# A change to a kernel

A Trainium2 kernel in raw Bass. Each change is traced through the code before it is run; then its result is given, and at the end why.

## The inputs

The reference program's inputs, by name, type and shape:

~~~text
x: float32 [3327, 256]
adj: float32 [3327, 3327]
L0_gnn_W: float32 [512, 256]
L0_gnn_a_w: float32 [256]
L0_gnn_a_b: float32 []
L0_gnn_fc_w: float32 [256, 256]
L0_gnn_fc_b: float32 [256]
L0_ffn_router_w: float32 [64, 256]
L0_ffn_w1: float32 [1024, 256]
L0_ffn_b1: float32 [1024]
L0_ffn_w2: float32 [256, 1024]
L0_ffn_b2: float32 [256]
L1_gnn_W_neigh: float32 [256, 256]
L1_gnn_b_neigh: float32 [256]
L1_gnn_W_self: float32 [256, 256]
L1_gnn_b_self: float32 [256]
L1_ffn_Wg: float32 [256, 8]
L1_ffn_bg: float32 [8]
L1_ffn_W1: float32 [8, 256, 1024]
L1_ffn_b1: float32 [8, 1024]
L1_ffn_W2: float32 [8, 512, 256]
L1_ffn_b2: float32 [8, 256]
~~~

## The kernel

This version passes the check below. Parts that the changes do not touch are left out, as marked.

~~~python
from contextlib import ExitStack
import concourse.bass as bass
from concourse import mybir
ALU = mybir.AluOpType
ACT = mybir.ActivationFunctionType
AX_X = mybir.AxisListType.X
F32 = mybir.dt.float32
F16 = mybir.dt.float16
BF16 = mybir.dt.bfloat16
F8 = mybir.dt.float8e4
I32 = mybir.dt.int32
ds = bass.ds
P = 128
N = 3327
T = -(-N // P)
NP = T * P
D = 256
KD = D // P
EPS = 1e-5
ALPHA = 0.2
FAR = float(2 ** 53)
EDGE_SCALE = float(2 ** 126)
H_SCALE = float(2 ** 11)
P_SCALE = float(2 ** 15)
assert T % 2 == 0 and NP - N < P
def wait(eng, sem, value):
    if not (isinstance(value, int) and value <= 0):
        eng.wait_ge(sem, value)
def steps(eng, body, first, last, total):
    for t in range(first):
        body(t, t % 2)
    with eng.Fori(first, last - 1, 2) as i:
# ... lines 33 to 36 left out
def pairs(eng, body):
    body(0)
    with eng.Fori(2, T - 1, 2) as t:
        body(t)
def semaphores(nc, ctx):
    made = []
    def make(name):
        made.append(nc.alloc_semaphore(name))
        return made[-1]
# ... lines 46 to 48 left out
    ctx.callback(give_back)
    return make
def settled(eng, passed, *waits):
    for sem, count in waits:
# ... lines 53 to 95 stand in the diff
        sem = semaphores(nc, ctx)
        X, H, S1, S2row, ident = t["X"], t["H"], t["S1"], t["S2row"], t["ident"]
        WT = sb("WT", [P, KD, 2 * D])
        awb = sb("awb", [P, KD, P])
# ... lines 100 to 112 stand in the diff
        block = ctx.enter_context(nc.Block())
        xv = dram["x"].rearrange("(t p) d -> p t d", p=P)
# ... lines 115 to 128 stand in the diff
            pe.wait_ge(w_in, 64)
            for k in range(KD):
                mm = nc.tensor.matmul(psU[:, :], awb[:, k, :], WT[:, k, :], start=(k == 0), stop=(k == KD - 1))
            mm.then_inc(u_done, 1)
            pe.wait_ge(ones_set, 1)
            for n, (a, b) in enumerate(chunks):
                pe.wait_ge(diag_done, b)
                wait(pe, row_copied, n - 1)
                nc.tensor.matmul(psR[:, n % 2, 0:(b - a) * P], ones[:, :],
                                 diag[:, a:b, :].rearrange("p t j -> p (t j)"),
                                 start=True, stop=True).then_inc(row_done, 1)
        @block.scalar
# ... lines 141 to 155 stand in the diff
                nc.scalar.copy(S2row[:, a * P:b * P], psR[:, n % 2, 0:(b - a) * P]).then_inc(row_copied, 1)
# ... lines 157 to 179 stand in the diff
                    nc.vector.tensor_scalar(S1[:, ds(i + u, 1)], s12[u][:, 0:1], ab[:, 0:1], None,
                                            ALU.add).then_inc(s1_done, 1)
                    nc.vector.tensor_scalar(diag[:, i + u, :], ident[:, :], s12[u][:, 1:2], None,
                                            ALU.mult).then_inc(diag_done, 1)
            pairs(dve, tile_pair)
TG = [(0, 8), (8, 16), (16, 24), (24, T)]
NG = len(TG)
def graph_attention(nc, t, dram):
# ... lines 188 to 198 stand in the diff
        fcb = sb("fcb", [P, D])
        big = sb("big", [P, 1])
        rowmax = [sb(f"rowmax{u}", [P, 1]) for u in range(2)]
        shifted = [sb(f"shifted{u}", [P, 1]) for u in range(2)]
        leaky = [sb(f"leaky{u}", [P, 1]) for u in range(2)]
        straight = [sb(f"straight{u}", [P, 1]) for u in range(2)]
        sloped = [sb(f"sloped{u}", [P, 1]) for u in range(2)]
# ... lines 206 to 211 left out
        ps = lambda n, s: ctx.enter_context(nc.psum_tensor(n, s, F32))
        psT = [ps(f"psT{u}", [P, 8 * P]) for u in range(2)]
# ... lines 214 to 217 left out
        w_in, pad_set, mask_waits = sem("b_w"), sem("b_pad"), sem("b_mask_waits")
        mask_ready, masked_ready, small, shift_ready = sem("b_mask"), sem("b_masked"), sem("b_small"), sem("b_shift")
        straight_ready, sloped_ready = sem("b_straight"), sem("b_sloped")
        probs_ready, turned, hi_ready, lo_ready = (sem("b_probs"), sem("b_turned"),
                                                                sem("b_hi"), sem("b_lo"))
        acc_ready, scale_ready, agg_part, agg_ready = sem("b_acc"), sem("b_scale"), sem("b_part"), sem("b_agg")
        agg_turned, aggT_ready, fc_ready, x_part, x_ready = (sem("b_aggt"), sem("b_aggT"), sem("b_fc"), sem("b_xp"),
# ... lines 225 to 231 stand in the diff
        def _(sp):
            sp.dma_start(fcw[:, :, :], dram["fcw"].rearrange("(k p) n -> p k n", p=P)).then_inc(w_in, 16)
            sp.dma_start(fcb[:, :], dram["fcb"]).then_inc(w_in, 16)
            def load(t, u):
                if live(t):
                    wait(sp, mask_ready, t - 1)
                    sp.dma_start(adjf[u][:, :], adjv[t, :, :]).then_inc(adj_in[u], 16)
            steps(sp, load, FIRST, LAST, T)
            sp.wait_ge(w_in, 32)
        @block.scalar
        def _(act):
            def hi(t, u, g):
                a, b = TG[g]
                act.wait_ge(turned, NG * t + g + 1)
                if g == 0:
                    wait(act, acc_ready, t - 1)
                nc.scalar.activation(PThi[u][:, a * P:b * P], psT[g % 2][:, 0:(b - a) * P], ACT.Copy,
                                     scale=P_SCALE).then_inc(hi_ready, 1)
            def no_edge(t, u):
                act.wait_ge(adj_in[u], 8 * (t - u) + 16)
                wait(act, masked_ready, t - 1)
                nc.scalar.activation(bias[u][:, 0:N], adjf[u][:, 0:N], ACT.Relu, bias=big[:, :],
# ... lines 254 to 289 stand in the diff
            nc.vector.memset(big[:, :], FAR).then_inc(pad_set, 1)
# ... lines 291 to 298 stand in the diff
                                        ALU.add).then_inc(small, 1)
                dve.wait_ge(small, 2 * t + 1)
                nc.vector.scalar_tensor_tensor(leaky[u][:, :], shifted[u][:, :], ALPHA, shifted[u][:, :],
                                               ALU.mult, ALU.max).then_inc(small, 1)
                dve.wait_ge(small, 2 * t + 2)
                nc.vector.tensor_tensor(straight[u][:, :], S1[:, ds(t, 1)], leaky[u][:, :],
                                        ALU.subtract).then_inc(shift_ready, 1)
                nc.vector.scalar_tensor_tensor(sloped[u][:, :], S1[:, ds(t, 1)], ALPHA, leaky[u][:, :], ALU.mult,
# ... lines 307 to 313 stand in the diff
                dve.wait_ge(hi_ready, NG * t + g + 1)
                nc.vector.scalar_tensor_tensor(PTlo[u][:, a * P:b * P], psT[g % 2][:, 0:(b - a) * P], P_SCALE,
                                               PThi[u][:, a * P:b * P], ALU.mult, ALU.subtract).then_inc(lo_ready, 1)
            def row_scale(t, u):
                dve.wait_ge(probs_ready, t + 1)
                nc.vector.reciprocal(rtotal[u][:, :], total[u][:, :]).then_inc(scale_ready, 1)
                dve.wait_ge(scale_ready, 2 * t + 1)
                nc.vector.tensor_scalar(rscale[u][:, :], rtotal[u][:, :], 1.0 / (H_SCALE * P_SCALE), None,
                                        ALU.mult).then_inc(scale_ready, 1)
            def aggregate(t, u):
# ... lines 324 to 326 left out
                nc.vector.tensor_scalar(part[:, :], acc[u][:, 0:D], rscale[u][:, :], None,
                                        ALU.mult).then_inc(agg_part, 1)
                dve.wait_ge(agg_part, t + 1)
                nc.vector.scalar_tensor_tensor(agg[u][:, :], acc[u][:, D:2 * D], rscale[u][:, :], part[:, :],
                                               ALU.mult, ALU.add).then_inc(agg_ready, 1)
            def residual(t, u):
                dve.wait_ge(fc_ready, t + 1)
# ... lines 334 to 358 stand in the diff
            steps(dve, iteration, FIRST, LAST, TOTAL)
        @block.tensor
        def _(pe):
            def turn(t, u, g):
                a, b = TG[g]
                if g == 0:
                    pe.wait_ge(probs_ready, t + 1)
                wait(pe, hi_ready, NG * t + g - 1)
                wait(pe, lo_ready, NG * t + g - 1)
                for j in range(a, b):
                    mm = nc.tensor.transpose(psT[g % 2][:, (j - a) * P:(j - a + 1) * P],
                                             probs[u][:, j * P:(j + 1) * P], ident[:, :])
                mm.then_inc(turned, 1)
            def products(t, u, g):
                a, b = TG[g]
                pe.wait_ge(lo_ready, NG * t + g + 1)
                if g == 0:
                    wait(pe, agg_ready, t - 1)
                for j in range(a, b):
                    high = (acc[u][:, :], PThi[u][:, j * P:(j + 1) * P], H[:, j, 0:2 * D])
                    low = (acc[u][:, 0:D], PTlo[u][:, j * P:(j + 1) * P], H[:, j, 0:D])
                    for n, (to, left, right) in enumerate((low, high) if j == T - 1 else (high, low)):
                        mm = nc.tensor.matmul(to, left, right, start=(j == 0 and n == 0), stop=(j == T - 1 and n == 1),
# ... lines 382 to 384 left out
            def iteration(t, u):
# ... lines 386 to 390 left out
                if live(t - 2):
                    pe.wait_ge(agg_ready, t - 1)
                    wait(pe, aggT_ready, t - 2)
                    for k in range(KD):
                        mm = nc.tensor.transpose(psA[:, k * P:(k + 1) * P], agg[u][:, k * P:(k + 1) * P], ident[:, :])
# ... lines 396 to 400 left out
                if live(t - 2):
                    pe.wait_ge(aggT_ready, t - 1)
                    wait(pe, x_part, t - 2)
                    for k in range(KD):
                        mm = nc.tensor.matmul(psF[:, 0:D], aggT[u][:, k, :], fcw[:, k, :], start=(k == 0),
                                              stop=(k == KD - 1))
                    mm.then_inc(fc_ready, 1)
# ... lines 408 to 413 left out
            pe.wait_ge(w_in, 32)
            pe.wait_ge(pad_set, 3)
            steps(pe, iteration, FIRST, LAST, TOTAL)
def normalised_projection(nc, t, name, w_dram, width, out, bias=None, HT=None, H=None, rows=None, preload=None):
    with ExitStack() as ctx:
# ... lines 419 to 425 stand in the diff
        psO = [ctx.enter_context(nc.psum_tensor(f"{name}_psO{u}", [P, 512], F32)) for u in range(2)]
        w_in, turned, hT_ready, copied, projected, out_ready = (sem("w"), sem("turned"), sem("hT"), sem("copied"),
                                                                sem("projected"), sem("out"))
        hi_ready, lo_ready, rows_ready, bias_ready = sem("hi"), sem("lo"), sem("rows"), sem("bias")
        if bias is not None:
            bias_sb = ctx.enter_context(nc.sbuf_tensor(name + "_bias", [P, 2, width], F32))
        block = ctx.enter_context(nc.Block())
        loads = 1 + len(bias or ())
        @block.sync
        def _(sp):
            sp.dma_start(W[:, :, :], w_dram.rearrange("(k p) n -> p k n", p=P)).then_inc(w_in, 16)
            if preload is not None:
                preload(sp)
            if bias is not None:
                for n, b in enumerate(bias):
                    sp.dma_start(bias_sb[:, n, :], b).then_inc(w_in, 16)
            sp.wait_ge(w_in, 16 * loads)
        @block.scalar
# ... lines 444 to 456 stand in the diff
                    wait(act, projected, i + u - 1)
                    nc.scalar.copy(hT[u][:, :, :].rearrange("p k n -> p (k n)"), psT[u][:, 0:D]).then_inc(hT_ready, 1)
# ... lines 459 to 473 stand in the diff
                    pe.wait_ge(hT_ready, i + u + 1)
                    wait(pe, out_ready, i + u - 1)
                    for k in range(KD):
                        mm = nc.tensor.matmul(psO[u][:, 0:width], hT[u][:, k, :], W[:, k, :], start=(k == 0),
                                              stop=(k == KD - 1))
                    mm.then_inc(projected, 1)
            pe.wait_ge(w_in, 16 * loads)
# ... lines 481 to 499 stand in the diff
                        nc.vector.tensor_tensor(out[:, i + u, :], psO[u][:, 0:width], bias_sb[:, 0, :],
# ... lines 501 to 520 stand in the diff
    def __init__(self, nc, ctx, name, E):
        sb = lambda n, s, d=F32: ctx.enter_context(nc.sbuf_tensor(f"{name}_{n}", s, d))
        self.nc, self.E = nc, E
        self.descending = sb("descending", [P, T, E])
        self.score = sb("score", [P, T, E])
        self.rest = sb("rest", [P, T, E])
        self.rank = sb("rank", [P, T])
        self.best = [sb(f"best{k}", [P, T]) for k in range(2)]
        self.one_hot = [sb(f"one_hot{k}", [P, T, E]) for k in range(2)]
    def steps(self, step, logits):
        nc, E, v = self.nc, self.E, self.nc.vector
        full = [P, T, E]
        for k in range(2):
            src = logits if k == 0 else self.rest
            step(v.tensor_reduce(self.best[k][:, :], src[:, :, :], AX_X, ALU.max))
            step(v.tensor_tensor(self.score[:, :, :], src[:, :, :], wide(self.best[k][:, :], full), ALU.is_equal))
            step(v.tensor_tensor(self.score[:, :, :], self.score[:, :, :], self.descending[:, :, :], ALU.mult))
            step(v.tensor_reduce(self.rank[:, :], self.score[:, :, :], AX_X, ALU.max))
            step(v.tensor_tensor(self.one_hot[k][:, :, :], self.score[:, :, :], wide(self.rank[:, :], full),
                                 ALU.is_equal))
            if k == 0:
                step(v.scalar_tensor_tensor(self.rest[:, :, :], self.one_hot[0][:, :, :], -FAR * FAR,
# ... lines 543 to 547 left out
CH = 256
# ... lines 549 to 551 left out
def capacity_ffn(nc, t, dram):
    with ExitStack() as ctx:
        sb = lambda n, s, d=F32: ctx.enter_context(nc.sbuf_tensor(n, s, d))
        sem = semaphores(nc, ctx)
        X, HT, L = t["X"], t["HT"], t["L0"]
# ... lines 557 to 560 left out
        G = [sb(f"G{u}", [P, MF, CH]) for u in range(2)]
# ... lines 562 to 564 left out
        before = sb("before", [P, T, E0])
# ... lines 566 to 570 left out
        ps = lambda n, s: ctx.enter_context(nc.psum_tensor(n, s, F32))
        psH = [ps(f"psH{u}", [P, 512]) for u in range(2)]
        psY = [ps(f"psY{u}", [P, 512]) for u in range(2)]
        psC = ps("psC", [P, RC, 512])
        w_in, r_in = sem("c_w"), sem("c_r")
# ... lines 576 to 581 stand in the diff
        W = T * E0 // RC
        @block.sync
        def _(sp):
            sp.dma_start(top.descending[:, :, :], dram["desc0"]).then_inc(r_in, 16)
            sp.dma_start(tri[:, :], dram["tri"]).then_inc(r_in, 16)
            sp.dma_start(ones[:, :], dram["ones"]).then_inc(r_in, 16)
            sp.dma_start(w1[:, :, :], dram["w1T"].rearrange("(k p) n -> p k n", p=P)).then_inc(w_in, 16)
            sp.dma_start(w2[:, :, :], dram["w2T"].rearrange("(k p) n -> p k n", p=P)).then_inc(w_in, 16)
            sp.dma_start(b1[:, :], dram["b1c"]).then_inc(w_in, 16)
            sp.dma_start(b2[:, :], dram["b2"]).then_inc(w_in, 16)
# ... lines 592 to 596 left out
            sp.wait_ge(w_in, 64)
        @block.tensor
        def _(pe):
            def hidden_part(c, u, m):
# ... lines 601 to 603 left out
                for k in range(KD):
                    mm = nc.tensor.matmul(psH[b % 2][:, (m % 2) * CH:(m % 2 + 1) * CH], w1[:, k, m * P:(m + 1) * P],
                                          HT[:, k, ds(c * CH, CH)], start=(k == 0), stop=(k == KD - 1))
                mm.then_inc(hidden, 1)
            def output_part(c, u, s):
                pe.wait_ge(active, MF * (c + 1))
                wait(pe, y_copied, 2 * c + s - 1)
                for m in range(MF):
                    mm = nc.tensor.matmul(psY[s][:, 0:D], G[u][:, m, s * P:(s + 1) * P], w2[:, m, :],
# ... lines 613 to 628 left out
            for stationary in (tri, ones):
                if stationary is ones:
                    pe.wait_ge(before_ready, 1)
                for c in range(RC):
                    flat = chosen[:, :, :].rearrange("p t e -> p (t e)")
                    mm = nc.tensor.matmul(psC[:, c, 0:W], stationary[:, :], flat[:, c * W:(c + 1) * W],
# ... lines 635 to 642 left out
        def _(act):
            def iteration(c, u):
                for m in range(MF):
# ... lines 646 to 648 left out
                    nc.scalar.activation(G[u][:, m, :], psH[m // 2 % 2][:, (m % 2) * CH:(m % 2 + 1) * CH], ACT.Gelu,
                                         bias=b1[:, m:m + 1]).then_inc(active, 1)
# ... lines 651 to 670 left out
        def _(dve):
# ... lines 672 to 685 left out
            step(v.tensor_tensor(share[1][:, :], e2[:, :], share[0][:, :], ALU.mult))
# ... lines 687 to 692 left out
            while reach < T:
                step(v.tensor_copy(b[:, 0:reach, :], a[:, 0:reach, :]))
                step(v.tensor_tensor(b[:, reach:T, :], a[:, reach:T, :], a[:, 0:T - reach, :], ALU.add))
                a, b, reach = b, a, 2 * reach
            step(v.tensor_tensor(before[:, 1:T, :], before[:, 1:T, :], a[:, 0:T - 1, :], ALU.add))
            for k in range(2):
                step(v.tensor_tensor(top.score[:, :, :], before[:, :, :], top.one_hot[k][:, :, :], ALU.mult))
                step(v.tensor_reduce(held[:, :], top.score[:, :, :], AX_X, ALU.add))
                step(v.scalar_tensor_tensor(share[k][:, :], held[:, :], float(CAP), share[k][:, :], ALU.is_lt,
                                            ALU.mult))
            step(v.tensor_tensor(gate[:, :], share[0][:, :], share[1][:, :], ALU.add))
            dve.wait_ge(w_in, 64)
            with dve.Fori(0, T) as i:
                dve.wait_ge(y_copied, i + 1)
                v.tensor_tensor(Y[:, i, :], Y[:, i, :], b2[:, :], ALU.add).then_inc(biased, 1)
# ... lines 708 to 718 stand in the diff
        degree = [sb(f"degree{u}", [P, 1]) for u in range(2)]
        rdegree = [sb(f"rdegree{u}", [P, 1]) for u in range(2)]
        agg = [sb(f"mean{u}", [P, D]) for u in range(2)]
        aggT = [sb(f"meanT{u}", [P, KD, P]) for u in range(2)]
        out = [sb(f"summed{u}", [P, D]) for u in range(2)]
        ps = lambda n: ctx.enter_context(nc.psum_tensor(n, [P, 512], F32))
        acc = [ps(f"sum{u}") for u in range(2)]
# ... lines 726 to 728 left out
        w_in, half_ready, ones_set = sem("d_w"), sem("d_half"), sem("d_ones")
        acc_ready, deg_ready, rdeg_ready, agg_ready = sem("d_acc"), sem("d_deg"), sem("d_rdeg"), sem("d_agg")
        turned, aggT_ready, proj_ready, out_ready, x_ready = (sem("d_turned"), sem("d_aggT"), sem("d_proj"),
# ... lines 732 to 734 left out
        FIRST, LAST, TOTAL = 4, T - 2, T + 2
        def live(t):
            return not isinstance(t, int) or 0 <= t < T
        @block.sync
        def _(sp):
            sp.dma_start(Wn[:, :, :], dram["WnT"].rearrange("(k p) n -> p k n", p=P)).then_inc(w_in, 16)
# ... lines 741 to 746 left out
        def _(act):
# ... lines 748 to 759 left out
        def _(pe):
            def products(t, u):
                pe.wait_ge(half_ready, t + 1)
                wait(pe, agg_ready, t - 1)
                for j in range(T):
# ... lines 765 to 767 left out
                    mm = nc.tensor.matmul(acc[u][:, 0:D], left, H[:, j, D + 2:2 * D + 2], start=False, stop=(j == T - 1),
                                          skip_group_check=True)
                mm.then_inc(acc_ready, 1)
            def iteration(t, u):
                if live(t - 1):
                    pe.wait_ge(agg_ready, t)
                    wait(pe, aggT_ready, t - 2)
                    for k in range(KD):
                        mm = nc.tensor.transpose(psA[1 - u][:, k * P:(k + 1) * P], agg[1 - u][:, k * P:(k + 1) * P],
                                                 ident[:, :])
                    mm.then_inc(turned, 1)
                if live(t - 2):
                    pe.wait_ge(aggT_ready, t - 1)
                    wait(pe, out_ready, t - 3)
                    for k in range(KD):
                        mm = nc.tensor.matmul(psF[u][:, 0:D], aggT[u][:, k, :], Wn[:, k, :], start=(k == 0),
# ... lines 784 to 791 left out
            steps(pe, whole, FIRST, LAST, TOTAL)
        @block.vector
        def _(dve):
            v = nc.vector
            v.memset(H[:, :, D:D + 1], 1.0).then_inc(ones_set, 1)
            def aggregate(t, u):
                dve.wait_ge(acc_ready, t + 1)
                v.tensor_scalar(degree[u][:, :], acc[u][:, D:D + 1], EPS, None, ALU.add).then_inc(deg_ready, 1)
                dve.wait_ge(deg_ready, t + 1)
                v.reciprocal(rdegree[u][:, :], degree[u][:, :]).then_inc(rdeg_ready, 1)
                dve.wait_ge(rdeg_ready, t + 1)
                wait(dve, turned, t - 1)
                v.tensor_scalar(agg[u][:, :], acc[u][:, 0:D], rdegree[u][:, :], 1.0 / H_SCALE, ALU.mult,
                                ALU.mult).then_inc(agg_ready, 1)
            def residual(t, u):
                dve.wait_ge(proj_ready, t + 1)
                wait(dve, x_ready, t - 1)
# ... lines 809 to 814 stand in the diff
                if live(t - 2):
                    residual(t - 2, u)
            steps(dve, iteration, FIRST, LAST, TOTAL)
# ... lines 818 to 820 left out
NS = (2 * NP - E1) // P + E1
assert NS * P >= 2 * NP
def dispatch(nc, t, dram):
    with ExitStack() as ctx:
        sb = lambda n, s, d=F32: ctx.enter_context(nc.sbuf_tensor(n, s, d))
        sem = semaphores(nc, ctx)
        L, rows, slots, share, expert = t["L1"], t["rows"], t["slots"], t["share"], t["expert"]
# ... lines 828 to 830 left out
        before = sb("before1", full)
# ... lines 832 to 837 left out
        passed = sb("passed", [P, NS, E1])
# ... lines 839 to 843 left out
        gap, grown, denominator = sb("gap", [P, T]), sb("odds", [P, T]), sb("denominator", [P, T])
        psC = ctx.enter_context(nc.psum_tensor("psC1", [P, 2, 512], F32))
        c_in, chain, chosen_ready, counted, gap_ready, grown_ready = (sem("e_in"), sem("e_chain"), sem("e_chosen"),
# ... lines 847 to 850 left out
        def _(sp):
# ... lines 852 to 856 left out
        def _(pe):
# ... lines 858 to 864 left out
        def _(act):
# ... lines 866 to 868 left out
        def _(dve):
# ... lines 870 to 921 left out
def expert_ffn(nc, t, dram):
    with ExitStack() as ctx:
        sb = lambda n, s, d=F32: ctx.enter_context(nc.sbuf_tensor(n, s, d))
        sem = semaphores(nc, ctx)
        W1, W2, expert, ident = t["W1"], t["W2"], t["expert"], t["ident"]
# ... lines 927 to 935 left out
        ps = lambda n, w: ctx.enter_context(nc.psum_tensor(n, [P, w], F32))
# ... lines 937 to 940 left out
        x_in = [sem(f"f_x{u}") for u in range(2)]
# ... lines 942 to 948 left out
        FIRST, LAST, TOTAL = 4, NS - 3 + (NS - 1) % 2, NS + 3
        def live(s):
            return not isinstance(s, int) or 0 <= s < NS
# ... lines 952 to 1027 left out
        def _(dve):
# ... lines 1029 to 1046 left out
def combine_and_store(nc, t, dram, out):
    with ExitStack() as ctx:
        sem = semaphores(nc, ctx)
        X, slots, share = t["X"], t["slots"], t["share"]
# ... lines 1051 to 1056 left out
        def _(pool):
# ... lines 1058 to 1063 left out
        def _(dve):
            for n in range(T):
# ... lines 1066 to 1068 left out
                for k in range(2):
                    nc.vector.scalar_tensor_tensor(X[:, n, :], results[:, n, k, :], share[k][:, n:n + 1], X[:, n, :],
                                                   ALU.mult, ALU.add).then_inc(added if k == 0 else done, 1)
# ... lines 1072 to 1074 left out
        def _(sp):
            for n in range(T):
                sp.wait_ge(done, n + 1)
                rows = min(P, N - n * P)
                sp.dma_start(out[n * P:n * P + rows, :], X[0:rows, n, :]).then_inc(stored, 16)
            sp.wait_ge(stored, 16 * T)
# ... lines 1081 to 1087 stand in the diff
            sa = lambda n, s, d=F32: att.enter_context(nc.sbuf_tensor(n, s, d))
            t["S1"] = sa("S1", [P, T])
            t["S2row"] = sa("S2row", [P, NP])
            attention_scores(nc, t, dram)
            graph_attention(nc, t, dram)
        with ExitStack() as ffn:
            t["HT"] = ffn.enter_context(nc.sbuf_tensor("HT", [P, KD, NP], F32))
            t["L0"] = ffn.enter_context(nc.sbuf_tensor("L0", [P, T, E0], F32))
            normalised_projection(nc, t, "r0p", dram["rwT"], E0, t["L0"], HT=t["HT"])
            capacity_ffn(nc, t, dram)
        with ExitStack() as agg:
            t["own"] = agg.enter_context(nc.sbuf_tensor("own", [P, T, D], F32))
            normalised_projection(nc, t, "self", dram["WsT"], D, t["own"], bias=(dram["b_self"], dram["b_neigh"]), H=t["H"])
# ... lines 1101 to 1107 left out
        with ExitStack() as experts:
            t["W1"] = experts.enter_context(nc.sbuf_tensor("W1", [P, E1, KD, 2 * F1], F32))
            t["W2"] = experts.enter_context(nc.sbuf_tensor("W2", [P, E1, KF, D], F32))
            with ExitStack() as route:
                t["rows"] = route.enter_context(nc.sbuf_tensor("rows", [P, T, D], F32))
                t["L1"] = route.enter_context(nc.sbuf_tensor("L1", [P, T, E1], F32))
# ... lines 1114 to 1121 left out
def kernel(**inputs):
# ... lines 1123 to 1163 left out
    dram = {k: nc.dram_tensor(k + "_dram", v.shape, mybir.dt.from_np(v.dtype), kind="ExternalInput").ap()
            for k, v in arrays.items()}
    for name in ("slot_rows", "slot_out"):
        dram[name] = nc.dram_tensor(name, (NS * P, D), F32, kind="Internal").ap()
# ... lines 1168 to 1171 left out
~~~

## The check

Each version is built for the chip and then run in the instruction-level simulator with its race detector on. The run must end, and the outputs must be finite and agree with the reference within bounds. A version can fail by a data race, a semaphore race, a deadlock, NaN or inf, wrong values, a read of memory that it has not written, or a refusal by the build. The simulator fills memory that was never written with NaN and refuses most reads of bytes that still belong to an earlier tile.

## Change 1, to the kernel above

~~~diff
--- before.py
+++ after.py
@@ -53,43 +53,43 @@
         wait(eng, sem, count)
     eng.sem_inc(passed, 1)
 class RowNorm:
-    def __init__(self, nc, ctx, make, name, X):
-        sb = lambda n, s: ctx.enter_context(nc.sbuf_tensor(f"{name}_{n}", s, F32))
-        sem = lambda n: make(f"{name}_{n}")
-        self.nc, self.X = nc, X
-        self.x = [sb(f"x{u}", [P, D]) for u in range(2)]
-        self.h = [sb(f"h{u}", [P, D]) for u in range(2)]
-        self.stats = [sb(f"stats{u}", [P, 6]) for u in range(2)]
-        self.mv = [sb(f"mv{u}", [P, 2]) for u in range(2)]
-        self.var = [sb(f"var{u}", [P, 1]) for u in range(2)]
-        self.std = [sb(f"std{u}", [P, 1]) for u in range(2)]
-        self.rstd = [sb(f"rstd{u}", [P, 1]) for u in range(2)]
-        self.passed = sem("passed")
-        self.staged, self.stats_done, self.mv_done = sem("staged"), sem("stats_done"), sem("mv_done")
-        self.var_done, self.std_done, self.rstd_done, self.h_done = (sem("var_done"), sem("std_done"),
-                                                                     sem("rstd_done"), sem("h_done"))
-    def stage(self, act, t, u):
-        wait(act, self.h_done, t - 1)
-        self.nc.scalar.copy(self.x[u][:, :], self.X[:, t, :]).then_inc(self.staged, 1)
-    def deviation(self, act, t, u):
-        act.wait_ge(self.var_done, t + 1)
-        self.nc.scalar.activation(self.std[u][:, :], self.var[u][:, :], ACT.Sqrt).then_inc(self.std_done, 1)
-    def variance(self, dve, t, u):
-        dve.wait_ge(self.staged, t + 1)
-        self.nc.vector.bn_stats(self.stats[u][:, :], self.x[u][:, :]).then_inc(self.stats_done, 1)
-        settled(dve, self.passed, (self.stats_done, t + 1))
-        self.nc.vector.bn_aggr(self.mv[u][:, :], self.stats[u][:, :]).then_inc(self.mv_done, 1)
-        dve.wait_ge(self.mv_done, t + 1)
-        self.nc.vector.tensor_scalar(self.var[u][:, :], self.mv[u][:, 1:2], EPS, None,
-                                     ALU.add).then_inc(self.var_done, 1)
-    def normalise(self, dve, t, u, others):
-        dve.wait_ge(self.std_done, t + 1)
-        self.nc.vector.reciprocal(self.rstd[u][:, :], self.std[u][:, :]).then_inc(self.rstd_done, 1)
-        dve.wait_ge(self.rstd_done, t + 1)
-        for sem in others:
-            wait(dve, sem, t - 1)
-        self.nc.vector.tensor_scalar(self.h[u][:, :], self.x[u][:, :], self.mv[u][:, 0:1], self.rstd[u][:, :],
-                                     ALU.subtract, ALU.mult).then_inc(self.h_done, 1)
+    def __init__(self, nc, ctx, make, name, stats):
+        sb = lambda n: ctx.enter_context(nc.sbuf_tensor(f"{name}_{n}", [P, T], F32))
+        self.nc, self.stats = nc, stats
+        self.sum, self.mean, self.gap, self.gap2, self.m2, self.var_in, self.var, self.std, self.rstd = (
+            sb(n) for n in ("sum", "mean", "gap", "gap2", "m2", "var_in", "var", "std", "rstd"))
+        self.chain, self.var_done, self.std_done = (make(f"{name}_{n}") for n in ("chain", "var_done", "std_done"))
+    def deviation(self, act):
+        act.wait_ge(self.var_done, 1)
+        self.nc.scalar.activation(self.std[:, :], self.var[:, :], ACT.Sqrt).then_inc(self.std_done, 1)
+    def finish(self, dve):
+        v = self.nc.vector
+        step = Chain(dve, self.chain)
+        even, odd = (lambda n: self.stats[:, :, n]), (lambda n: self.stats[:, :, 3 + n])
+        v.tensor_tensor(self.sum[:, :], even(1), odd(1), ALU.add).then_inc(self.chain, 1)
+        v.tensor_tensor(self.gap[:, :], even(1), odd(1), ALU.subtract).then_inc(self.chain, 1)
+        v.tensor_tensor(self.m2[:, :], even(2), odd(2), ALU.add).then_inc(self.chain, 1)
+        step.count = 3
+        dve.wait_ge(self.chain, 3)
+        v.tensor_scalar(self.mean[:, :], self.sum[:, :], 0.5, None, ALU.mult).then_inc(self.chain, 1)
+        v.tensor_tensor(self.gap2[:, :], self.gap[:, :], self.gap[:, :], ALU.mult).then_inc(self.chain, 1)
+        v.tensor_scalar(self.var_in[:, :], self.m2[:, :], 1.0 / D, EPS, ALU.mult, ALU.add).then_inc(self.chain, 1)
+        step.count = 6
+        dve.wait_ge(self.chain, 6)
+        v.scalar_tensor_tensor(self.var[:, :], self.gap2[:, :], 0.25, self.var_in[:, :], ALU.mult,
+                               ALU.add).then_inc(self.var_done, 1)
+        dve.wait_ge(self.std_done, 1)
+        step(v.reciprocal(self.rstd[:, :], self.std[:, :]))
+    def normalise(self, h, rows, t):
+        return self.nc.vector.tensor_scalar(h, rows, self.mean[:, ds(t, 1)], self.rstd[:, ds(t, 1)],
+                                            ALU.subtract, ALU.mult)
+class Chain:
+    def __init__(self, eng, sem):
+        self.eng, self.sem, self.count = eng, sem, 0
+    def __call__(self, instruction):
+        self.count += 1
+        instruction.then_inc(self.sem, 1)
+        self.eng.wait_ge(self.sem, self.count)
 def attention_scores(nc, t, dram):
     with ExitStack() as ctx:
         sb = lambda n, s, d=F32: ctx.enter_context(nc.sbuf_tensor(n, s, d))
@@ -100,13 +100,16 @@
         ab = sb("ab", [P, 1])
         ones = sb("ones", [P, P])
         U = sb("U", [P, 2 * D])
-        norm = RowNorm(nc, ctx, sem, "ln0", X)
+        norm = RowNorm(nc, ctx, sem, "ln0", t["stats"])
+        h = [sb(f"h{u}", [P, D]) for u in range(2)]
         s12 = [sb(f"s12_{u}", [P, 2]) for u in range(2)]
         junk = sb("junk_a", [P, 4, D])
         diag = sb("diag", [P, T, P])
         psU = ctx.enter_context(nc.psum_tensor("psU", [P, 2 * D], F32))
         psR = ctx.enter_context(nc.psum_tensor("psR", [P, 2, 512], F32))
-        x_in, w_in = sem("x_in"), sem("aw_in")
+        XG = [(0, 7), (7, 14), (14, 20), (20, T)]
+        x_in = [sem(f"x_in{n}") for n in range(len(XG))]
+        w_in, h_done, stats_done = sem("aw_in"), sem("a_h"), sem("a_stats")
         u_done, u_copied, ones_set, s1_done = sem("u_done"), sem("u_copied"), sem("ones_set"), sem("a_s1")
         hi_done, lo_done, s_done, diag_done = sem("a_hi"), sem("a_lo"), sem("a_s"), sem("a_diag")
         row_done, row_copied = sem("a_row"), sem("a_rowcp")
@@ -115,14 +118,14 @@
         chunks = [(c, min(c + 4, T)) for c in range(0, T, 4)]
         @block.sync
         def _(sp):
-            for n in range(2):
-                half = T // 2
-                sp.dma_start(X[:, n * half:(n + 1) * half, :], xv[:, n * half:(n + 1) * half, :]).then_inc(x_in, 16)
+            for n, (a, b) in enumerate(XG):
+                sp.dma_start(X[:, a:b, :], xv[:, a:b, :]).then_inc(x_in[n], 16)
             sp.dma_start(WT[:, :, :], dram["WT"].rearrange("(k p) n -> p k n", p=P)).then_inc(w_in, 16)
             sp.dma_start(awb[:, :, :], dram["awb"]).then_inc(w_in, 16)
             sp.dma_start(ab[:, :], dram["ab"]).then_inc(w_in, 16)
             sp.dma_start(ident[:, :], dram["ident"]).then_inc(w_in, 16)
-            sp.wait_ge(x_in, 32)
+            for n in range(len(XG)):
+                sp.wait_ge(x_in[n], 16)
             sp.wait_ge(w_in, 64)
         @block.tensor
         def _(pe):
@@ -141,15 +144,11 @@
         def _(act):
             act.wait_ge(u_done, 1)
             nc.scalar.copy(U[:, :], psU[:, :]).then_inc(u_copied, 1)
-            act.wait_ge(x_in, 32)
+            norm.deviation(act)
             def tile_pair(i):
                 for u in range(2):
-                    norm.stage(act, i + u, u)
-                for u in range(2):
-                    norm.deviation(act, i + u, u)
-                for u in range(2):
-                    act.wait_ge(norm.h_done, i + u + 1)
-                    nc.scalar.activation(H[:, i + u, 0:D], norm.h[u][:, :], ACT.Copy, scale=H_SCALE).then_inc(hi_done, 1)
+                    act.wait_ge(h_done, i + u + 1)
+                    nc.scalar.activation(H[:, i + u, 0:D], h[u][:, :], ACT.Copy, scale=H_SCALE).then_inc(hi_done, 1)
             pairs(act, tile_pair)
             for n, (a, b) in enumerate(chunks):
                 act.wait_ge(row_done, n + 1)
@@ -157,23 +156,29 @@
         @block.vector
         def _(dve):
             nc.vector.memset(ones[:, :], 1.0).then_inc(ones_set, 1)
+            for n, (a, b) in enumerate(XG):
+                dve.wait_ge(x_in[n], 16)
+                for i in range(a, b):
+                    nc.vector.bn_stats(t["stats"][:, i, :], X[:, i, :]).then_inc(stats_done, 1)
+            dve.wait_ge(stats_done, T)
+            norm.finish(dve)
             dve.wait_ge(u_copied, 1)
             dve.wait_ge(w_in, 64)
             def tile_pair(i):
                 for u in range(2):
-                    norm.variance(dve, i + u, u)
-                for u in range(2):
-                    norm.normalise(dve, i + u, u, [])
-                for u in range(2):
-                    dve.wait_ge(norm.h_done, i + u + 1)
                     wait(dve, s_done, 2 * (i + u) - 2)
-                    nc.vector.tensor_tensor_reduce(junk[:, 2 * u, :], norm.h[u][:, :], U[:, 0:D], 1.0, 0.0, ALU.mult,
+                    wait(dve, lo_done, i + u - 1)
+                    norm.normalise(h[u][:, :], X[:, i + u, :], i + u).then_inc(h_done, 1)
+                for u in range(2):
+                    dve.wait_ge(h_done, i + u + 1)
+                    wait(dve, s_done, 2 * (i + u) - 2)
+                    nc.vector.tensor_tensor_reduce(junk[:, 2 * u, :], h[u][:, :], U[:, 0:D], 1.0, 0.0, ALU.mult,
                                                    ALU.add, s12[u][:, 0:1]).then_inc(s_done, 1)
-                    nc.vector.tensor_tensor_reduce(junk[:, 2 * u + 1, :], norm.h[u][:, :], U[:, D:2 * D], 1.0, 0.0, ALU.mult,
+                    nc.vector.tensor_tensor_reduce(junk[:, 2 * u + 1, :], h[u][:, :], U[:, D:2 * D], 1.0, 0.0, ALU.mult,
                                                    ALU.add, s12[u][:, 1:2]).then_inc(s_done, 1)
                 for u in range(2):
                     dve.wait_ge(hi_done, i + u + 1)
-                    nc.vector.scalar_tensor_tensor(H[:, i + u, D:2 * D], norm.h[u][:, :], H_SCALE, H[:, i + u, 0:D],
+                    nc.vector.scalar_tensor_tensor(H[:, i + u, D:2 * D], h[u][:, :], H_SCALE, H[:, i + u, 0:D],
                                                    ALU.mult, ALU.subtract).then_inc(lo_done, 1)
                 for u in range(2):
                     dve.wait_ge(s_done, 2 * (i + u + 1))
@@ -188,11 +193,12 @@
     with ExitStack() as ctx:
         sb = lambda n, s, d=F32: ctx.enter_context(nc.sbuf_tensor(n, s, d))
         sem = semaphores(nc, ctx)
-        X, H, S1, S2row, ident = t["X"], t["H"], t["S1"], t["S2row"], t["ident"]
+        X, H, S1, S2row, ident, stats = t["X"], t["H"], t["S1"], t["S2row"], t["ident"], t["stats"]
+        stats_done = sem("b_stats")
         adjf = [sb(f"adjf{u}", [P, NP]) for u in range(2)]
         bias = [sb(f"maskbias{u}", [P, NP], BF16) for u in range(2)]
+        score = [sb(f"score{u}", [P, NP]) for u in range(2)]
         probs = [sb(f"probs{u}", [P, NP]) for u in range(2)]
-        grown = [sb(f"grown{u}", [P, NP]) for u in range(2)]
         PThi = [sb(f"PThi{u}", [P, NP], F16) for u in range(2)]
         PTlo = [sb(f"PTlo{u}", [P, NP], F16) for u in range(2)]
         fcw = sb("fcw", [P, KD, D])
@@ -225,7 +231,7 @@
                                                              sem("b_x"))
         block = ctx.enter_context(nc.Block())
         adjv = dram["adj"].rearrange("(t p) j -> t p j", p=P)
-        FIRST, LAST, TOTAL = 4, T - 2, T + 2
+        FIRST, LAST, TOTAL = 4, T - 4, T + 2
         def live(t):
             return not isinstance(t, int) or 0 <= t < T
         @block.sync
@@ -254,36 +260,37 @@
                                      scale=-EDGE_SCALE).then_inc(mask_ready, 1)
             def straight_exp(t, u):
                 act.wait_ge(shift_ready, 2 * t + 2)
-                wait(act, probs_ready, t - 1)
-                nc.scalar.activation(grown[u][:, 0:N], probs[u][:, 0:N], ACT.Exp,
+                wait(act, turned, NG * (t - 1))
+                nc.scalar.activation(probs[u][:, 0:N], score[u][:, 0:N], ACT.Exp,
                                      bias=straight[u][:, :]).then_inc(straight_ready, 1)
             def sloped_exp(t, u):
                 act.wait_ge(straight_ready, t + 1)
-                nc.scalar.activation(probs[u][:, 0:N], probs[u][:, 0:N], ACT.Exp, bias=sloped[u][:, :],
+                nc.scalar.activation(score[u][:, 0:N], score[u][:, 0:N], ACT.Exp, bias=sloped[u][:, :],
                                      scale=ALPHA).then_inc(sloped_ready, 1)
             def iteration(t, u):
                 if live(t):
                     hi(t, u, 0)
                     hi(t, u, 1)
+                if live(t + 1):
+                    straight_exp(t + 1, 1 - u)
+                if live(t):
+                    hi(t, u, 2)
                 if live(t - 2):
                     act.wait_ge(agg_turned, t - 1)
                     wait(act, fc_ready, t - 3)
                     nc.scalar.copy(aggT[u][:, :, :].rearrange("p k n -> p (k n)"), psA[:, 0:D]).then_inc(aggT_ready, 1)
-                if live(t + 1):
-                    straight_exp(t + 1, 1 - u)
-                if live(t + 2):
-                    no_edge(t + 2, u)
                 if live(t):
-                    hi(t, u, 2)
+                    hi(t, u, 3)
                 if live(t + 1):
                     sloped_exp(t + 1, 1 - u)
-                if live(t):
-                    hi(t, u, 3)
+                if live(t + 3):
+                    no_edge(t + 3, 1 - u)
             act.wait_ge(pad_set, 3)
             no_edge(0, 0)
             no_edge(1, 1)
             straight_exp(0, 0)
             sloped_exp(0, 0)
+            no_edge(2, 0)
             steps(act, iteration, FIRST, LAST, TOTAL)
         @block.vector
         def _(dve):
@@ -291,8 +298,8 @@
             for u in range(2):
                 nc.vector.memset(probs[u][:, N:NP], 0.0).then_inc(pad_set, 1)
             def masked(t, u):
-                settled(dve, mask_waits, (mask_ready, t + 1), (turned, NG * (t - 1)))
-                nc.vector.tensor_tensor_reduce(probs[u][:, 0:N], S2row[:, 0:N], bias[u][:, 0:N], 1.0, -2 * FAR,
+                settled(dve, mask_waits, (mask_ready, t + 1), (probs_ready, t - 1))
+                nc.vector.tensor_tensor_reduce(score[u][:, 0:N], S2row[:, 0:N], bias[u][:, 0:N], 1.0, -2 * FAR,
                                                ALU.subtract, ALU.max, rowmax[u][:, :]).then_inc(masked_ready, 1)
                 dve.wait_ge(masked_ready, t + 1)
                 nc.vector.tensor_tensor(shifted[u][:, :], rowmax[u][:, :], S1[:, ds(t, 1)],
@@ -307,7 +314,7 @@
                                                ALU.subtract).then_inc(shift_ready, 1)
             def combine(t, u):
                 dve.wait_ge(sloped_ready, t + 1)
-                nc.vector.scalar_tensor_tensor(probs[u][:, 0:N], grown[u][:, 0:N], 1.0, probs[u][:, 0:N], ALU.mult,
+                nc.vector.scalar_tensor_tensor(probs[u][:, 0:N], score[u][:, 0:N], 1.0, probs[u][:, 0:N], ALU.mult,
                                                ALU.max, accum_out=total[u][:, :]).then_inc(probs_ready, 1)
             def lo(t, u, g):
                 a, b = TG[g]
@@ -334,25 +341,26 @@
                 nc.vector.tensor_tensor(X[:, t, :], psF[:, 0:D], X[:, t, :], ALU.add).then_inc(x_part, 1)
                 dve.wait_ge(x_part, t + 1)
                 nc.vector.tensor_tensor(X[:, t, :], X[:, t, :], fcb[:, :], ALU.add).then_inc(x_ready, 1)
+                dve.wait_ge(x_ready, t + 1)
+                nc.vector.bn_stats(stats[:, t, :], X[:, t, :]).then_inc(stats_done, 1)
             def iteration(t, u):
                 if live(t):
                     lo(t, u, 0)
                     lo(t, u, 1)
-                if live(t + 1):
-                    masked(t + 1, 1 - u)
+                if live(t + 2):
+                    masked(t + 2, u)
                 if live(t):
                     lo(t, u, 2)
-                if live(t + 1):
-                    combine(t + 1, 1 - u)
-                if live(t):
                     lo(t, u, 3)
                 if live(t - 1):
                     aggregate(t - 1, 1 - u)
-                if live(t + 1):
-                    row_scale(t + 1, 1 - u)
                 if live(t - 2):
                     residual(t - 2, u)
+                if live(t + 1):
+                    combine(t + 1, 1 - u)
+                    row_scale(t + 1, 1 - u)
             masked(0, 0)
+            masked(1, 1)
             combine(0, 0)
             row_scale(0, 0)
             dve.wait_ge(w_in, 32)
@@ -419,7 +427,9 @@
         make = semaphores(nc, ctx)
         sem = lambda n: make(f"{name}_{n}")
         X, ident = t["X"], t["ident"]
-        norm = RowNorm(nc, ctx, make, name + "_ln", X)
+        norm = RowNorm(nc, ctx, make, name + "_ln", t["stats"])
+        h = [ctx.enter_context(nc.sbuf_tensor(f"{name}_h{u}", [P, D], F32)) for u in range(2)]
+        h_done = sem("h_done")
         W = ctx.enter_context(nc.sbuf_tensor(name + "_W", [P, KD, width], F32))
         hT = [ctx.enter_context(nc.sbuf_tensor(f"{name}_hT{u}", [P, KD, P], F32)) for u in range(2)]
         psT = [ctx.enter_context(nc.psum_tensor(f"{name}_psT{u}", [P, 512], F32)) for u in range(2)]
@@ -444,13 +454,9 @@
         def _(act):
             def tile_pair(i):
                 for u in range(2):
-                    norm.stage(act, i + u, u)
-                for u in range(2):
-                    norm.deviation(act, i + u, u)
-                for u in range(2):
                     if H is not None:
-                        act.wait_ge(norm.h_done, i + u + 1)
-                        nc.scalar.activation(H[:, i + u, 0:D], norm.h[u][:, :], ACT.Copy,
+                        act.wait_ge(h_done, i + u + 1)
+                        nc.scalar.activation(H[:, i + u, 0:D], h[u][:, :], ACT.Copy,
                                              scale=H_SCALE).then_inc(hi_ready, 1)
                 for u in range(2):
                     act.wait_ge(turned, i + u + 1)
@@ -459,15 +465,16 @@
                     if HT is not None:
                         nc.scalar.copy(HT[:, :, ds((i + u) * P, P)],
                                        psT[u][:, 0:D].rearrange("p (k n) -> p k n", k=KD)).then_inc(copied, 1)
+            norm.deviation(act)
             pairs(act, tile_pair)
         @block.tensor
         def _(pe):
             def tile_pair(i):
                 for u in range(2):
-                    pe.wait_ge(norm.h_done, i + u + 1)
+                    pe.wait_ge(h_done, i + u + 1)
                     wait(pe, copied if HT is not None else hT_ready, i + u - 1)
                     for k in range(KD):
-                        mm = nc.tensor.transpose(psT[u][:, k * P:(k + 1) * P], norm.h[u][:, k * P:(k + 1) * P],
+                        mm = nc.tensor.transpose(psT[u][:, k * P:(k + 1) * P], h[u][:, k * P:(k + 1) * P],
                                                  ident[:, :])
                     mm.then_inc(turned, 1)
                 for u in range(2):
@@ -481,19 +488,23 @@
             pairs(pe, tile_pair)
         @block.vector
         def _(dve):
-            def tile_pair(i):
-                for u in range(2):
-                    norm.variance(dve, i + u, u)
-                for u in range(2):
-                    norm.normalise(dve, i + u, u, [turned])
+            def produce(i):
+                for u in range(2):
+                    wait(dve, turned, i + u - 1)
+                    if H is not None:
+                        wait(dve, lo_ready, i + u - 1)
+                    if rows is not None:
+                        wait(dve, rows_ready, i + u - 1)
+                    norm.normalise(h[u][:, :], X[:, i + u, :], i + u).then_inc(h_done, 1)
                 for u in range(2):
                     if H is not None:
                         dve.wait_ge(hi_ready, i + u + 1)
-                        nc.vector.scalar_tensor_tensor(H[:, i + u, D + 2:2 * D + 2], norm.h[u][:, :], H_SCALE,
+                        nc.vector.scalar_tensor_tensor(H[:, i + u, D + 2:2 * D + 2], h[u][:, :], H_SCALE,
                                                        H[:, i + u, 0:D], ALU.mult, ALU.subtract).then_inc(lo_ready, 1)
                     if rows is not None:
-                        dve.wait_ge(norm.h_done, i + u + 1)
-                        nc.vector.tensor_copy(rows[:, i + u, :], norm.h[u][:, :]).then_inc(rows_ready, 1)
+                        dve.wait_ge(h_done, i + u + 1)
+                        nc.vector.tensor_copy(rows[:, i + u, :], h[u][:, :]).then_inc(rows_ready, 1)
+            def collect(i):
                 for u in range(2):
                     dve.wait_ge(projected, i + u + 1)
                     if bias is not None:
@@ -501,20 +512,18 @@
                                                 ALU.add).then_inc(out_ready, 1)
                     else:
                         nc.vector.tensor_copy(out[:, i + u, :], psO[u][:, 0:width]).then_inc(out_ready, 1)
+            norm.finish(dve)
             if bias is not None:
                 dve.wait_ge(w_in, 16 * loads)
                 if len(bias) == 2:
                     nc.vector.tensor_tensor(bias_sb[:, 0, :], bias_sb[:, 0, :], bias_sb[:, 1, :],
                                             ALU.add).then_inc(bias_ready, 1)
                     dve.wait_ge(bias_ready, 1)
-            pairs(dve, tile_pair)
-class Chain:
-    def __init__(self, eng, sem):
-        self.eng, self.sem, self.count = eng, sem, 0
-    def __call__(self, instruction):
-        self.count += 1
-        instruction.then_inc(self.sem, 1)
-        self.eng.wait_ge(self.sem, self.count)
+            produce(0)
+            with dve.Fori(2, T - 1, 2) as i:
+                produce(i)
+                collect(i - 2)
+            collect(T - 2)
 def wide(ap, shape):
     return ap.unsqueeze(2).to_broadcast(shape)
 class TopTwo:
@@ -576,6 +585,7 @@
         hidden, active, y_done, y_copied = sem("c_hidden"), sem("c_active"), sem("c_y"), sem("c_ycp")
         chain, chosen_ready, counted, before_ready, exp_in, exp_out = (sem("c_chain"), sem("c_chosen"), sem("c_counted"),
                                                                sem("c_before"), sem("c_expin"), sem("c_expout"))
+        stats_done = sem("c_stats")
         biased, x_ready, zero_set, zeroed = sem("c_biased"), sem("c_x"), sem("c_zero"), sem("c_zeroed")
         zero = sb("zero", [P, D])
         block = ctx.enter_context(nc.Block())
@@ -708,11 +718,14 @@
                 dve.wait_ge(biased, i + 1)
                 v.scalar_tensor_tensor(X[:, i, :], Y[:, i, :], gate[:, ds(i, 1)], X[:, i, :], ALU.mult,
                                        ALU.add).then_inc(x_ready, 1)
+                dve.wait_ge(x_ready, i + 1)
+                v.bn_stats(t["stats"][:, i, :], X[:, i, :]).then_inc(stats_done, 1)
 def mean_aggregation(nc, t, dram):
     with ExitStack() as ctx:
         sb = lambda n, s, d=F32: ctx.enter_context(nc.sbuf_tensor(n, s, d))
         sem = semaphores(nc, ctx)
-        X, H, own, ident = t["X"], t["H"], t["own"], t["ident"]
+        X, H, own, ident, stats = t["X"], t["H"], t["own"], t["ident"], t["stats"]
+        stats_done = sem("d_stats")
         adjf = [sb(f"adjTf{u}", [P, NP]) for u in range(2)]
         adjh = [sb(f"adjTh{u}", [P, NP], F16) for u in range(2)]
         Wn = sb("Wn", [P, KD, D])
@@ -809,6 +822,8 @@
                 v.tensor_tensor(out[u][:, :], psF[u][:, 0:D], own[:, t, :], ALU.add).then_inc(out_ready, 1)
                 dve.wait_ge(out_ready, t + 1)
                 v.scalar_tensor_tensor(X[:, t, :], out[u][:, :], 0.0, X[:, t, :], ALU.max, ALU.add).then_inc(x_ready, 1)
+                dve.wait_ge(x_ready, t + 1)
+                v.bn_stats(stats[:, t, :], X[:, t, :]).then_inc(stats_done, 1)
             def iteration(t, u):
                 if live(t):
                     aggregate(t, u)
@@ -1081,7 +1096,7 @@
 def gnn_program(nc, dram, out):
     with ExitStack() as ctx:
         sb = lambda n, s, d=F32: ctx.enter_context(nc.sbuf_tensor(n, s, d))
-        t = {"X": sb("X", [P, T, D]), "ident": sb("ident", [P, P])}
+        t = {"X": sb("X", [P, T, D]), "ident": sb("ident", [P, P]), "stats": sb("stats", [P, T, 6])}
         H_scope = ctx.enter_context(ExitStack())
         t["H"] = H_scope.enter_context(nc.sbuf_tensor("H", [P, T, 2 * D + 2], F16))
         with ExitStack() as att:
~~~

### Trace

1. The diff by hunk:
   - `RowNorm`: `[P, T]` buffers, semaphores `chain`, `var_done`, `std_done`. `Chain` moves up.
   - `attention_scores`: four x loads on `x_in[n]`, own `h[u]`, `h_done`, `stats_done`, and `bn_stats` into `t["stats"]`.
   - `graph_attention`: `score` replaces `grown`, `masked` runs two tiles ahead, `no_edge` three, LAST becomes T-4, activation and vector orders change, `bn_stats` joins `residual`.
   - `normalised_projection`: `produce`/`collect` pipeline.
   - `capacity_ffn`, `mean_aggregation`: `bn_stats` after the X update.
   - `gnn_program`: `stats` `[P, T, 6]`.

2. Constants: T = 26, NP = 3328, one pad column. Stats cost 26·6·4 = 624 B per partition. `score` has the size of `grown`, and each norm's nine arrays cost 936 B in place of larger staging tiles. Growth is small, so no sum is needed.

3. `finish`. Do the chain counts hold? Three instructions bring `chain` to 3 and `wait_ge(self.chain, 3)` follows. Three more bring 6, waited. `var` increments `var_done`, the activation engine waits for 1 and raises `std_done`, and the reciprocal is the seventh increment, waited by `step`. Every same-engine read-after-write has its semaphore, which the Trainium skill's VectorE page requires because DRAIN does not protect it.

4. Values: with halves of 128 elements, mean = (me + mo)/2 and variance = (Me + Mo)/256 + (me - mo)²/4. The code gives exactly this plus EPS, if a `bn_stats` record is count, mean, count·variance for the even and then the odd elements. The Trainium skill does not say the layout. Six values over two halves, indices 1, 2 and 4, 5, and division by D agree with that reading. 256 elements per call is what the earlier code used.

5. Who writes `stats` before each `finish`? In attention, four groups (0,7), (7,14), (14,20), (20,26) cover 26 tiles, each load has its own semaphore waited at 16, and `dve.wait_ge(stats_done, T)` precedes `finish`. The `r0p` projection follows `graph_attention`, whose `residual` writes all 26 records. `self` follows `capacity_ffn`, whose `Fori(0, T)` writes all. The later router follows `mean_aggregation`, with `residual` for t-2 up to 25. Outside attention, each record is taken after `wait_ge(x_ready, ...)` on the final X. The last `stats_done` is not waited in those blocks, so the block boundary must order completion; the last X write (`x_ready`) in the earlier `capacity_ffn` and `residual` crosses it unwaited in the same way, and the next phase read X.

6. Attention start: is there a cycle? Vector waits `std_done`; scalar first waits `u_done`, produced by tensor from `w_in` loads alone. There is none.

7. Attention pairs. At i = 0 the waits vanish. At i = 2, u = 0: `s_done` ≥ 2 and `lo_done` ≥ 1, so tile 0's readers of `h[0]` are done, including the scalar read, because `lo` waits `hi_done`. u = 1: 4 and 2. At i = 24: 46 and 23, tiles through 22. The removed `variance` waits also ordered older `s12` reads; `dve.wait_ge(h_done, i + u + 1)` now waits on an instruction issued after those reads on the FIFO vector queue, before `s12` is rewritten. That closes the removed wait.

8. Operands of `normalise`: two fp32 `[P, 1]` pointer scalars of one dtype, X in SBUF. Register slices such as `gate[:, ds(i, 1)]` already serve as scalar operands. `stats[:, :, n]` keeps dim 0 as partitions with step 6 inside the row. Both are legal.

9. Projection, `h[u]` reuse. `produce(2)`, u = 0: `turned` ≥ 1, `lo_ready` ≥ 1, `rows_ready` ≥ 1, so tile 0 is read out by tensor, vector and (through `hi_ready`) scalar. The last pair i = 24 waits 23 and 24.

10. Does the delayed `collect` lock? Tensor pair i turns tiles i, i+1, then projects after `out_ready` ≥ i-1 and ≥ i, supplied by `collect(i - 2)`. Vector runs `produce(i)`, `collect(i - 2)`, `produce(i + 2)`. The last needs `turned` ≥ i+1 and i+2, which tensor raises before projecting. Scalar's hi part of pair i needs its pair i-2 finished, needing `projected` ≥ i-2 at most. There is no cycle. The loop gives i = 2..24, collecting tiles 0..23, and `collect(T - 2)` takes 24 and 25.

11. Graph loop bounds: steps unroll 0..3, loop 4..21, unroll 22..27. Inside the loop t+3 ≤ 24 < 26, so assuming `live` for register values is right. With the old LAST = 24, t = 23 would have asked for tile 26; T-4 closes that.

12. Could `masked(t + 2)` overwrite `score[u]` early? Its last reader is `combine(t)`, and `(probs_ready, t - 1)` becomes t+1 here, so combines 0..t are done. That combine waited `sloped_ready`, so both exponentials of t are finished and `straight[u]`, `sloped[u]` may be overwritten too. `masked(0)` and `masked(1)` have nothing to wait for there.

13. `probs[u]`: `straight_exp(t + 1)` waits `turned` ≥ 4t, all turns of tiles through t-1, the former user. At t+1 = 2 that is 4, tile 0. `combine` reads both operands after `sloped_ready`, which follows `straight_ready`. Its maximum of the two exponentials is the old result with the buffers exchanged. The pad column memset of `probs` is untouched.

14. `bias[u]`: `no_edge(t + 3)` waits `masked_ready` ≥ t+2, covering tile t+1, the last user. `adj_in` for tile 2 is 8·2+16 = 32, the second load; tile 3 on u = 1 also 32. The load of tile t+3 needs `mask_ready` ≥ t+2, already raised by tile t+1.

15. Progress, t = 4. Vector `masked(6)` needs `mask_ready` 7, from scalar's iteration 3. Scalar `straight_exp(5)` needs `shift_ready` 12, from vector iteration 3. Scalar's `no_edge(7)` needs `masked_ready` 6, vector iteration 3. `combine(5)` needs `sloped_exp(5)`, after hi 3 of tile 4. At the start, `masked(1)` needs `mask_ready` 2, raised before `straight_exp(0)`, and `no_edge(2)` needs only `masked_ready` 1. At the tail, t = 26 aggregates 25 and t = 27 finishes residual 25.

16. Does moving `hi(t, u, 2)` before the `aggT` copy lock tensor? It would if the third turn came after the `fc` matmuls, which wait `aggT_ready`. The calls of `turn` stand in left-out lines, some of them before `fc`, so this stays undecided. Printed lines show no cycle.

17. `row_scale(t + 1)` still follows `aggregate(t - 1)`, the last user of `rscale[1-u]`, and first waits `probs_ready` of the later `combine`. `total[1-u]` was consumed before `scale_ready` was waited.

18. No fault is found. The riskiest access is the early write of `score[u]` by `masked(t + 2)`, closed by `(probs_ready, t - 1)`. What remains open is the unseen tensor order of step 16 and the record layout of step 4. The forecast is a pass.

Verdict before the run: it passes the check (chance of passing: 81 in 100).

### Result

The version passed the check.

## Why change 1 passed

A near version failed with a data race:

~~~text
RaceCondition: Single-core race (core 0)
WRITE(self_h0) without proper synchronization with prior op READ(self_h0) which is DVE instruction #903, but this WRITE is only synchronized with DVE instructions through #902.
Prior Instruction I-3174 : DVE TensorScalarPtr wait:S[self_hi]>=1 out=[dt.float16@H_set+258:[[13364, 128], [1, 256]]] in=[dt.float32@self_h0_set:[[256, 128], [1, 256]], 2048, dt.float16@H_set:[[13364, 128], [1, 256]]] op0=AluOpType.mult reverse0=False op1=AluOpType.subtract reverse1=False apply_transpose=False is_tensor_scalar_addr=False is_scalar_tensor_tensor=True is_tensor_tensor_scan=False negate_second_output=False  update:S[self_lo]++1
[cut]
~~~

From that version to this one:

~~~diff
--- before.py
+++ after.py
@@ -493,5 +493,7 @@
                     wait(dve, turned, i + u - 1)
                     if H is not None:
-                        wait(dve, hi_ready, i + u - 1)
+                        wait(dve, lo_ready, i + u - 1)
+                    if rows is not None:
+                        wait(dve, rows_ready, i + u - 1)
                     norm.normalise(h[u][:, :], X[:, i + u, :], i + u).then_inc(h_done, 1)
                 for u in range(2):
~~~

The easiest place to break was the reuse of `h[u]` in `produce`. `norm.normalise(h[u][:, :], ...)` overwrites a buffer that the vector engine's own `scalar_tensor_tensor` read one pair earlier. `wait(dve, lo_ready, i + u - 1)` keeps it right: at i = 2, u = 0 it demands `lo_ready` ≥ 1, the completion of tile 0's reader.

The near version waited on `hi_ready` there. That counts the scalar engine's read, not the vector one. Its message names the `self_h0` reader as DVE #903, waiting `S[self_hi]>=1` and updating `S[self_lo]`, with the write synchronized only through #902. That #902 is tile 1's `normalise` is likely.

The message shows the rule: a DVE write over bytes that an earlier DVE instruction read needs a wait or an explicit drain that covers that read, and queue order alone is not accepted.

The old kernel was protected by chained waits. After the lo reads, the next pair's `variance` ran, and `settled(dve, self.passed, (self.stats_done, t + 1))`, then `mv_done` and `rstd_done`, were waited before `h` was written. The change removed them. `rows_ready` guards the `tensor_copy` reader in the same way; the near version lacked that wait too, but its message names only the `self_lo` reader, and a version that lacks `rows_ready` alone was not run.

The trace in hindsight. The forecast was right. Step 9 decided it: it named `lo_ready` ≥ 1 and `rows_ready` ≥ 1 at i = 2 and saw that the scalar read is covered through `hi_ready`. Step 7 did the same for `lo_done` in the attention block, and traced the removed waits there to the `h_done` wait.



Step 4 guessed the `bn_stats` record layout; the value check supports it in the simulator. Step 16 rested on left-out tensor lines; the run shows no deadlock. Step 5 assumed that the block boundary orders the last `bn_stats`; the race detector raised nothing, which says nothing further about a chip. The router's call also stands in left-out lines.

To carry over. When staging is removed and a double buffer is rewritten directly by the engine that also reads it, check that the waits before the rewrite cover that engine's own last read of the buffer, by the semaphore of that reader, here `lo_ready`, or of a later compute instruction of that engine, or by an explicit drain, and not only an earlier reader's such as `hi_ready`.
